# A change to a kernel

A Trainium2 kernel in raw Bass. Each change is traced through the code before it is run; then its result is given, and at the end why.

## The inputs

From the reference program:

~~~python
kernel_name = 'mk_decoder_preln_d2_seqx_r8_ce5e76'
~~~

The reference program's inputs, by name, type and shape:

~~~text
x: float32 [4, 256, 256]
ctx_512: float32 [4, 256, 64]
L0_attn_w_project: float32 [768, 256]
L0_attn_w_out: float32 [256, 256]
L0_xattn_W_k: float32 [64, 64]
L0_xattn_b_k: float32 [64]
L0_xattn_ln_gamma: float32 [256]
L0_xattn_ln_beta: float32 [256]
L0_ffn_w1: float32 [1024, 256]
L0_ffn_w2: float32 [1024, 256]
L0_ffn_w3: float32 [256, 1024]
L1_attn_Wq: float32 [256, 256]
L1_attn_Wk: float32 [256, 64]
L1_attn_Wv: float32 [256, 64]
L1_attn_Wproj: float32 [256, 256]
L1_xattn_Wq: float32 [2048, 256]
L1_xattn_w_kc_q: float32 [16, 128, 192]
L1_xattn_w_kc_kv: float32 [16, 128, 64]
L1_xattn_W_qr: float32 [16, 192, 64]
L1_xattn_W_kr: float32 [16, 64, 64]
L1_xattn_Wo: float32 [256, 2048]
L1_ffn_gate_w: float32 [32, 256]
L1_ffn_gate_bias: float32 [32]
L1_ffn_w1: float32 [32, 256, 128]
L1_ffn_w2: float32 [32, 128, 256]
L1_ffn_w3: float32 [32, 256, 128]
L1_ffn_shared_gate: float32 [256, 256]
L1_ffn_shared_up: float32 [256, 256]
L1_ffn_shared_down: float32 [256, 256]
~~~

## The kernel

This version passes the check below. Parts that the changes do not touch are left out, as marked.

~~~python
from contextlib import ExitStack
import concourse.bass as bass
from concourse import mybir
F32 = mybir.dt.float32
BF16 = mybir.dt.bfloat16
F32R = mybir.dt.float32r
U32 = mybir.dt.uint32
ALU = mybir.AluOpType
ACT = mybir.ActivationFunctionType
AX = mybir.AxisListType
P = 128
D = 256
NB = 4
SEQ = 256
KD = D // P
NT = NB * SEQ // P
NH = 16
HD = D // NH
# ... lines 19 to 26 left out
NE = 32
TOPK = 4
# ... lines 29 to 32 left out
CAP = 2 * (2 * 128 * TOPK // NE)
EC = 8
NC = NE // EC
SLOTS = EC * CAP
KS = SLOTS // P
STAGES = 6
class Steps:
    def __init__(self, eng, sem):
        self.eng, self.sem, self.done, self.shift = eng, sem, 0, 0
    def mark(self, ins):
        ins.then_inc(self.sem, 1)
        self.done += 1
    def wait(self):
        self.eng.wait_ge(self.sem, self.shift + self.done)
    def wait_apart(self, scrap):
        self.wait()
        self.eng.memset(scrap, 0.0)
    def loop(self, i, first, per):
        self.shift, self.done, self.first, self.per = i * per + first, 0, first, per
    def end(self, count, name):
        assert self.done == self.per, (name, "increments in an iteration:", self.done)
        self.shift, self.done = 0, self.first + count * self.per
# ... lines 55 to 62 left out
def build(nc, a, out):
    ctx = ExitStack()
    with ctx:
        def sb(name, shape, dt=F32):
            return ctx.enter_context(nc.sbuf_tensor(name, shape, dt))
# ... lines 68 to 74 stand in the diff
        X = sb("X", [P, NT, D])
        ident = sb("ident", [P, P])
        ident_h = sb("ident_h", [P, P], BF16)
        causal = sb("causal", [P, P])
        causal_h = sb("causal_h", [P, P], BF16)
        head_rows = sb("head_rows", [P, 8])
# ... lines 81 to 86 stand in the diff
        veps = sb("veps", [P, 2])
        rstd = sb("rstd", [P, 2])
        xns = sb("xns", [P, 2, 2, D])
        xn = xns[:, 0]
        xnTs = sb("xnTs", [P, 2, KD, SEQ])
        xnT = xnTs[:, 0]
        wqkv1 = sb("wqkv1", [P, KD, 384])
        wo1 = sb("wo1", [P, KD, D])
# ... lines 95 to 103 left out
        work = sb("work", [P, 14 * 512])
# ... lines 105 to 118 left out
        gamma = sb("gamma", [P, D])
        beta = sb("beta", [P, D])
        ctb = sb("ctb", [DC, SEQ])
        kvT = sb("kvT", [DC, SEQ])
        kvj = sb("kvj", [P, 2, DC])
        outT = sb("outT", [DC, SEQ])
# ... lines 125 to 131 stand in the diff
        s1 = w_ff[:, 0:2048].rearrange("p (k n) -> p k n", k=KD)
        s2 = w_ff[:, 2048:4096].rearrange("p (k n) -> p k n", k=KD)
        s3 = w_ff[:, 4096:6144].rearrange("p (k n) -> p k n", k=FF // P)
# ... lines 135 to 143 stand in the diff
        grcp = sb("grcp", [P, 2, 16])
        gscl = sb("gscl", [P, 2, 16])
        xq = xn
# ... lines 147 to 153 stand in the diff
        wo_x = raw[:, 8192:12288].rearrange("p (h n) -> p h n", h=NH)
        wqr = raw[0:64, 12288:15360].rearrange("p (h n) -> p h n", h=NH)
        wkr = raw[0:64, 15360:16384].rearrange("p (h n) -> p h n", h=NH)
# ... lines 157 to 160 left out
        kvr = at("kvr", [P, NT, 2, DC], 10240)
        kk = at("kk", [P, NB, 2, SEQ], 0, F32R)
        zz = at("zz", [P, 2, SEQ], 8192, F32R)
# ... lines 164 to 168 left out
        px = work[:, 3840:4864].rearrange("p (i r n) -> p i r n", i=2, r=2)
        pxT = work[:, 4864:5888].rearrange("p (i k n) -> p i k n", i=2, k=2)
# ... lines 171 to 179 stand in the diff
        su = sb("su", [P, KD, FS])
        sd = sb("sd", [P, KD, D])
        later = sb("later", [P, 128 + 32 + 64 + 16])
        before = later[:, 0:128]
# ... lines 184 to 194 stand in the diff
        gs = work[:, 1792:1824].rearrange("p (t g) -> p t g", t=NT)
        cmp_a = work[:, 1824:1952].rearrange("p (t g k) -> p t g k", t=NT, g=NG)
# ... lines 197 to 205 left out
        wrcp = work[:, 4040:4048]
        wgt = work[:, 4048:4304].rearrange("p (t e) -> p t e", t=NT)
        keep = work[:, 4304:4560].rearrange("p (t e) -> p t e", t=NT)
        posm = work[:, 4560:4816].rearrange("p (t e) -> p t e", t=NT)
# ... lines 210 to 220 left out
        setup = sem("setup")
# ... lines 222 to 225 left out
        xn_ready = sem("xn_ready")
        xnTp_ready = sem("xnTp_ready")
        xnT_ready = sem("xnT_ready")
        x_done = sem("x_done")
# ... lines 230 to 248 left out
        y_ready = sem("y_ready")
# ... lines 250 to 293 left out
        pxT_ready = sem("pxT_ready")
        cx_psum = sem("cx_psum")
# ... lines 296 to 316 stand in the diff
        ob_psum = sem("ob_psum")
        ob_ready = sem("ob_ready")
# ... lines 319 to 322 left out
        def _(sp):
            def load(dst, src, s):
                sp.dma_start(dst, src).then_inc(s, 16)
# ... lines 326 to 372 left out
            sp.wait_ge(x_done, NB * STAGES + (NC * NT // 2 if STAGES > 5 else 0))
            sp.dma_start(out.rearrange("(t p) d -> p t d", p=P), X[:]).then_inc(s_out, 16)
            sp.wait_ge(s_out, 16)
        @block.gpsimd
        def _(pool):
            pool.memset(ones[:], 1.0).then_inc(setup, 1)
# ... lines 379 to 385 stand in the diff
                                   ALU.add).then_inc(veps_s, 1)
                pool.wait_ge(veps_s, n + 1)
                pool.tensor_tensor(rstd[:], veps[:], halfneg[:], ALU.pow).then_inc(rstd_s, 1)
            def norm(n):
                rstd_of(n, 1e-5, mv_ready, veps_ready, rstd_ready)
            def attention(l):
                for u, b, j in slots():
                    v = u + 2
                    if 0 <= v < UNITS:
# ... lines 395 to 399 left out
                        for e in range(2):
                            pool.tensor_tensor(kM[:, v % 2, e, :], kT[:, (v // PAIRS) % 2, g, :],
                                               head_rows[:, 2 * pj + e:2 * pj + e + 1].to_broadcast([P, SEQ]),
                                               ALU.mult).then_inc(kM_ready[l], 1)
# ... lines 404 to 407 left out
            if STAGES > 1:
                pool.wait_ge(s_ctx, 7 * 16)
                with pool.Fori(0, NB) as b:
                    pool.tensor_copy(ctb[:].unsqueeze(1), ctxT[:, bass.ts(b, 1), :]).then_inc(ctb_ready, 1)
# ... lines 412 to 418 left out
            if STAGES > 4:
                norm(4 * NB)
                for u, b, h in cross_slots():
                    v = u + 1
                    if 0 <= v < CROSS:
# ... lines 424 to 426 left out
                        for f in range(2):
                            pool.tensor_tensor(qx_r[:, v % 2, f], qx_c[:, v % 2, f], qx_s[:, v % 2, 1 - f],
                                               ALU.add).then_inc(qx_ready, 1)
# ... lines 430 to 448 stand in the diff
            def copy_xnT(n):
                act.wait_ge(xnTp_ready, n + 1)
                act.activation(xnT[:], bank[:, 7, :].rearrange("p (k n) -> p k n", k=KD), ACT.Copy).then_inc(xnT_ready, 1)
            def attention(l):
# ... lines 453 to 466 left out
                shared = bank[:, 7, :].rearrange("p (k n) -> p k n", k=KD)
                for u, b, j in slots():
                    if 0 <= u + 1 < UNITS:
                        exps(u + 1)
                    if 0 <= u < UNITS:
# ... lines 472 to 474 left out
                        act.activation(probT[:, u % 2, 4:6, :], bank[:, 5, 0:256].rearrange("p (m n) -> p m n", m=2),
                                       ACT.Copy).then_inc(pT5_ready[l], 1)
# ... lines 477 to 504 left out
            if STAGES > 2:
# ... lines 506 to 512 left out
                with act.Fori(0, NB) as b:
                    copy_xnT(b + 2 * NB)
                    for r in range(2):
                        for c in range(2):
                            act.wait_ge(hid_psum, b * 4 + (2 * r + c + 1))
                            act.activation(gate_f[:, r, c * 512:(c + 1) * 512], bank[:, 2 * c, :], ACT.Silu,
                                           scale=wmean[:, 0:1]).then_inc(gate_ready, 1)
# ... lines 520 to 526 left out
            if STAGES > 4:
# ... lines 528 to 535 left out
                for g in range(PAIRS // 2):
                    act.wait_ge(fold_psum, NH + NH // 4 + g + 1)
                    act.activation(Cx[:, 2 * g:2 * g + 2], bank[:, g % 2, :].rearrange("p (j n) -> p j n", j=2),
                                   ACT.Copy).then_inc(fold_act, 1)
                act.wait_ge(kvrT_psum, 1)
                act.activation(kk[:, :, 0, :], bank[:, 5:7, :].rearrange("p a (b n) -> p (a b) n", b=2), ACT.Copy).then_inc(kk_lead, 1)
                copy_xnT(4 * NB)
                for u, b, h in cross_slots():
                    w = u - 4
                    if w >= 0 and w % 2 == 1:
                        j = w // 2
                        act.wait_ge(cT_psum, j + 1)
                        act.activation(cT[:, j % 2], bank[:, 2, 256:512], ACT.Copy).then_inc(cT_ready, 1)
# ... lines 549 to 557 left out
                    if 0 <= u < CROSS:
# ... lines 559 to 561 left out
                        act.activation(zz[:, u % 2], bank[:, 2, 0:SEQ], ACT.Copy).then_inc(z_ready, 1)
                    if 0 <= w < CROSS:
# ... lines 564 to 566 left out
                        act.activation(pxT[:, w % 2], bank[:, 5, :].rearrange("p (k n) -> p k n", k=2), ACT.Copy).then_inc(pxT_ready, 1)
                    if h == 8 and 0 <= b < NB - 1:
                        act.wait_ge(xnTp_ready, 4 * NB + b + 2)
# ... lines 570 to 598 stand in the diff
            dve.tensor_copy(ident_h[:], ident[:]).then_inc(casts, 1)
            dve.tensor_copy(causal_h[:], causal[:]).then_inc(casts, 1)
            dve.wait_ge(s_x, 16)
            def norm(n, b, st):
                for r in range(2):
                    st.mark(dve.bn_stats(stat[:, r, :], X[:, bass.ts(b, 2), :][:, r, :]))
                st.wait_apart(scrap[:])
                for r in range(2):
                    dve.bn_aggr(mv[:, r, :], stat[:, r, :]).then_inc(mv_ready, 1)
                dve.wait_ge(mv_ready, 2 * n + 2)
                dve.wait_ge(rstd_ready, n + 1)
                for r in range(2):
                    dve.tensor_scalar(xn[:, r, :], X[:, bass.ts(b, 2), :][:, r, :], mv[:, r, 0:1], rstd[:, r:r + 1],
                                      ALU.subtract, ALU.mult).then_inc(xn_ready, 1)
            def add_y(n, b, col, scale=None):
                dve.wait_ge(y_ready, n + 1)
                xb = X[:, bass.ts(b, 2), :]
                y = col.rearrange("p (r n) -> p r n", r=2)
                if scale is None:
                    dve.tensor_tensor(xb, y, xb, ALU.add).then_inc(x_done, 1)
                else:
                    dve.scalar_tensor_tensor(xb, y, scale, xb, ALU.mult, ALU.add).then_inc(x_done, 1)
            def attention(l, st):
                def row_max(u):
                    i = u % 2
                    for r in range(2):
                        dve.wait_ge(s_ready[l], 2 * u + r + 1)
                        n = SEQ if r else P
                        dve.tensor_reduce(nmax[:, i, 2 * r:2 * r + 2],
                                          bank[:, 2 * i + r, 0:2 * n].rearrange("p (e n) -> p e n", e=2),
                                          AX.X, ALU.max, negate=True).then_inc(max_ready[l], 1)
# ... lines 630 to 642 left out
                def rope(n, r):
                    dve.wait_ge(proj[1], 4 * n + r + 1)
                    src = bank[:, 7, 0:320].rearrange("p (h n) -> p h n", n=HD)
# ... lines 646 to 690 left out
            if STAGES > 1:
                st = Steps(dve, dve_steps[1])
                with dve.Fori(0, NB) as b:
# ... lines 694 to 719 left out
                    for r in range(2):
                        xb = X[:, bass.ts(b, 2), :][:, r, :]
# ... lines 722 to 780 left out
            if STAGES > 3:
                dve.wait_ge(s_w1, 4 * 16)
                dve.wait_ge(x_done, 3 * NB)
                attention(1, Steps(dve, dve_steps[3]))
            if STAGES > 4:
                dve.wait_ge(s_wx, 10 * 16)
                st = Steps(dve, dve_steps[4])
                src = ctxk[:].rearrange("p (b r) n -> p b r n", b=NB)
                dve.tensor_tensor(kv_c, src, cosk[:].unsqueeze(1).to_broadcast([P, NB, 2, DC]), ALU.mult).then_inc(kv_parts, 1)
                for f in range(2):
                    o = DC // 2 * f
                    dve.tensor_tensor(kv_s[:, :, :, o:o + 32], src[:, :, :, 32 - o:64 - o],
                                      sink[:, :, o:o + 32].unsqueeze(1).to_broadcast([P, NB, 2, 32]), ALU.mult).then_inc(kv_parts, 1)
                dve.wait_ge(kv_parts, 3)
                for e in range(2):
                    dve.tensor_tensor(kvr[:, :, e, :], kv_c.rearrange("p b r n -> p (b r) n"),
                                      kv_s.rearrange("p b r n -> p (b r) n"), ALU.add).then_inc(kvr_ready, 1)
                def cross_stats(b):
                    for r in range(2):
                        st.mark(dve.bn_stats(stat[:, r, :], X[:, 2 * b + r, :]))
                    st.wait()
                    for r in range(2):
                        dve.bn_aggr(mv[:, r, :], stat[:, r, :]).then_inc(mv_ready, 1)
                def cross_apply(b):
                    dve.wait_ge(mv_ready, 2 * (4 * NB + b) + 2)
                    dve.wait_ge(rstd_ready, 4 * NB + b + 1)
# ... lines 807 to 812 stand in the diff
                dve.wait_ge(kk_lead, 1)
                dve.tensor_tensor(kk[:, :, 1, :], bank[:, 5:7, :].rearrange("p a (b n) -> p (a b) n", b=2),
                                  kk[:, :, 0, :].bitcast(F32), ALU.subtract).then_inc(kk_ready, 1)
                for u, b, h in cross_slots():
                    w = u - 1
                    if 0 <= w < CROSS:
                        dve.wait_ge(sx_ready, w + 1)
                        dve.tensor_reduce(nmax[:, w % 2, 0:2], bank[:, 3 + w % 2, :].rearrange("p (r n) -> p r n", r=2),
                                          AX.X, ALU.max, negate=True).then_inc(mx_ready, 1)
                    w = u + 1
                    if w < CROSS:
# ... lines 824 to 827 left out
                        dve.tensor_tensor(qx_c[:, w % 2], q, cosq[:], ALU.mult).then_inc(qx_cs, 1)
                        dve.tensor_tensor(qx_s[:, w % 2], q, sinq[:], ALU.mult).then_inc(qx_cs, 1)
                    if 0 <= u < CROSS:
                        dve.wait_ge(z_ready, u + 1)
                        dve.tensor_tensor(zz[DC:P, u % 2], bank[DC:P, 2, 0:SEQ], zz[DC:P, u % 2].bitcast(F32),
                                          ALU.subtract).then_inc(z_split, 1)
                    w = u - 2
                    if 0 <= w < CROSS:
# ... lines 836 to 841 left out
                        st.wait()
                        dve.tensor_tensor(cn[:, j % 2, :, e * DC:(e + 1) * DC],
                                          bank[:, 6, 0:256].rearrange("p (r n) -> p r n", r=2)[:, :, e * DC:(e + 1) * DC],
                                          rsum[:, :, k:k + 1].to_broadcast([P, 2, DC]), ALU.mult).then_inc(cn_ready, 1)
                    if 0 <= b < NB - 1:
                        if h == 4:
# ... lines 848 to 871 stand in the diff
                step(dve.tensor_tensor(scb, sc, gbias[:].unsqueeze(1).to_broadcast([P, NT, NE]), ALU.add))
# ... lines 873 to 878 stand in the diff
                own = gs.unsqueeze(3).to_broadcast([P, NT, NG, NG])
                st.mark(dve.tensor_tensor(cmp_a, other, own, ALU.is_gt))
                step(dve.tensor_tensor(cmp_b, other, own, ALU.is_equal))
                step(dve.tensor_tensor(cmp_b, cmp_b, earlier.rearrange("p (g k) -> p g k", g=NG).unsqueeze(1).to_broadcast(
                    [P, NT, NG, NG]), ALU.mult))
                step(dve.tensor_tensor(cmp_a, cmp_a, cmp_b, ALU.add))
                step(dve.tensor_reduce(rank, cmp_a.rearrange("p t g k -> p (t g) k"), AX.X, ALU.add))
                step(dve.tensor_scalar(rank, rank, 2.0, None, ALU.is_lt))
# ... lines 887 to 898 stand in the diff
                                              idx_f[:, t, 0:TOPK].unsqueeze(1).to_broadcast([P, NE, TOPK]), ALU.is_equal))
# ... lines 900 to 905 stand in the diff
                    if t < NT - 1:
                        step(dve.tensor_tensor(seen[:, t], seen[:, t - 1], mask[:, t - 1], ALU.add))
                    else:
                        dve.tensor_tensor(seen[:, t], seen[:, t - 1], mask[:, t - 1], ALU.add).then_inc(mask_ready, 1)
                step(dve.tensor_tensor(wgt, sc, mask, ALU.mult))
                step(dve.tensor_reduce(wsum, wgt, AX.X, ALU.add))
# ... lines 912 to 941 stand in the diff
            mm, tr = pe.matmul, pe.transpose
            pe.wait_ge(s_const, 3 * 16)
            pe.wait_ge(casts, 2)
            def turn_xn(n, ready=None, count=None, then=None):
                pe.wait_ge(xn_ready if ready is None else ready, 2 * n + 2 if ready is None else count)
                for k in range(KD):
                    for r in range(2):
                        o = tr(bank[:, 7, k * SEQ + r * P:k * SEQ + (r + 1) * P], xn[:, r, k * P:(k + 1) * P], ident[:])
                o.then_inc(xnTp_ready, 1)
                if then:
                    then()
                pe.wait_ge(xnT_ready, n + 1)
            def attention(l):
                def score(u):
# ... lines 956 to 962 left out
                    for r in range(2):
# ... lines 964 to 967 left out
                        mm(view[:, :, n - P:n], ident_h[:], causal_h[:].unsqueeze(1).to_broadcast([P, 2, P]),
                           start=False, stop=True, skip_group_check=True).then_inc(s_ready[l], 1)
# ... lines 970 to 1067 left out
            if STAGES > 1:
                pe.wait_ge(s_ctx, 7 * 16)
                with pe.Fori(0, NB) as b:
                    pe.wait_ge(ctb_ready, b + 1)
                    for r in range(2):
                        mm(bank[:, 1, r * DC:(r + 1) * DC], ctb[:, r * P:(r + 1) * P], wk[:], start=True, stop=True,
                           skip_group_check=True)
                    mm(bank[0:DC, 0, 0:SEQ], wk[:], ctb[:], start=True, stop=True).then_inc(kv_psum, 1)
                    turn_xn(b + NB)
                    pe.wait_ge(kvj_ready, b + 1)
                    for k in range(2):
                        o = mm(bank[0:DC, 2, 0:SEQ], kvj[:, k, :], xnT[:, k, :], start=(k == 0), stop=(k == 1))
# ... lines 1080 to 1082 left out
                    for r in range(2):
                        o = mm(bank[:, 3, r * SEQ:(r + 1) * SEQ], outT[:, r * P:(r + 1) * P], kvT[:], start=True, stop=True,
# ... lines 1085 to 1091 stand in the diff
                with pe.Fori(0, NB) as b:
                    turn_xn(b + 2 * NB, xq_ready, b + 1)
                    def hidden(r):
                        for c in range(2):
                            if r == 1:
                                pe.wait_ge(hid_used, b * 4 + (c + 1))
                            for w, src in enumerate((s1, s2)):
# ... lines 1099 to 1115 left out
                    o.then_inc(y_ready, 1)
# ... lines 1117 to 1119 left out
            if STAGES > 4:
# ... lines 1121 to 1148 left out
                for u, b, h in cross_slots():
# ... lines 1150 to 1195 left out
                    if w >= 0 and w % 2 == 1:
# ... lines 1197 to 1203 left out
                        if j % PAIRS == PAIRS - 1:
                            o.then_inc(y_ready, 1)
# ... lines 1206 to 1224 left out
                    if h == 8 and 0 <= b < NB - 1:
                        pe.wait_ge(xn_ready, 2 * (4 * NB + b + 1) + 2)
                        pe.wait_ge(qx_cs, 2 * (u + 1))
                        for k in range(KD):
                            for r in range(2):
                                o = tr(bank[:, u % 2, k * SEQ + r * P:k * SEQ + (r + 1) * P],
                                       xns[:, (b + 1) % 2, r, k * P:(k + 1) * P], ident[:])
# ... lines 1232 to 1279 stand in the diff
                        for e in range(EC):
                            for k in range(KD):
                                o = mm(bank[:, 4 + w, e * CAP:(e + 1) * CAP],
# ... lines 1283 to 1304 stand in the diff
           L1_xattn_w_kc_q, L1_xattn_w_kc_kv, L1_xattn_W_qr, L1_xattn_W_kr, L1_xattn_Wo, L1_ffn_gate_w,
           L1_ffn_gate_bias, L1_ffn_w1, L1_ffn_w2, L1_ffn_w3, L1_ffn_shared_gate, L1_ffn_shared_up, L1_ffn_shared_down):
# ... lines 1307 to 1324 left out
        np.broadcast_to(np.arange(NE, dtype=f), (P, NE)),
        np.broadcast_to(np.arange(CAP, dtype=f), (P, CAP)),
# ... lines 1327 to 1337 left out
    def rows(w, k):
# ... lines 1339 to 1363 left out
~~~

## The check

Each version is built for the chip and then run in the instruction-level simulator with its race detector on. The run must end, and the outputs must be finite and agree with the reference within bounds. A version can fail by a data race, a semaphore race, a deadlock, NaN or inf, wrong values, a read of memory that it has not written, or a refusal by the build. The simulator fills memory that was never written with NaN and refuses most reads of bytes that still belong to an earlier tile.

## Change 1, to the kernel above

~~~diff
--- before.py
+++ after.py
@@ -68,7 +68,7 @@
         def sem(name):
             return ctx.enter_context(nc.semaphore(name))
         room = (nc.sbuf_base + 31) // 32 * 32
-        sb("shared_room", [P, 4096])
+        sb("shared_room", [P, 4096 + 8])
         def at(name, shape, start, dt=F32):
             return nc.alloc_sbuf_tensor_at(name, shape, dt, offset=room + start)
         bank = ctx.enter_context(nc.psum_tensor("bank", [P, 8, 512], F32))
@@ -81,6 +81,7 @@
         ones = sb("ones", [P, P])
         halfneg = sb("halfneg", [P, 2])
         epsilons = sb("epsilons", [P, 4])
+        many_halves = sb("many_halves", [P, 2, NT])
         scrap = sb("scrap", [P, 1])
         stat = sb("stat", [P, 2, 6])
         mv = sb("mv", [P, 2, 2])
@@ -125,7 +126,9 @@
         simn = work[:, 0:512].rearrange("p (r n) -> p r n", r=2)
         simg = work[:, 512:1024].rearrange("p (r n) -> p r n", r=2)
         prob_x = work[:, 1024:1536].rearrange("p (r n) -> p r n", r=2)
-        early = sb("early", [P, 2 * EC * 768])
+        early_at = (nc.sbuf_base + 31) // 32 * 32 - room
+        early = at("early", [P, 2 * EC * 768], early_at)
+        sb("early_room", [P, 2 * EC * 768 + 8])
         wqkv0 = early[:, 0:1536].rearrange("p (k n) -> p k n", k=KD)
         wo0 = early[:, 1536:2048].rearrange("p (k n) -> p k n", k=KD)
         w_ff = early[:, 2048:2048 + 6144]
@@ -135,9 +138,9 @@
         Aq = early[:, 0:6144].rearrange("p (h k n) -> p h k n", h=NH, k=KD)
         Gq = early[0:HC, 6144:10240].rearrange("p (m e n) -> p m e n", m=2 * NH, e=2)
         Cx = early[:, 10240:12288].rearrange("p (j n) -> p j n", j=PAIRS)
-        hot = early[:, 0:4096].rearrange("p (t n) -> p t n", t=NT)
-        hotw = early[:, 4096:8192].rearrange("p (t n) -> p t n", t=NT)
-        hotT = early[:, 8192:12288].rearrange("p (t k n) -> p t k n", t=NT, k=KS)
+        hot = [at(f"hot{i}", [P, NT, SLOTS], early_at + i * NT * SLOTS * 4, F32R) for i in range(2)]
+        hotT = at("hotT", [P, NT, KS, P], early_at + 2 * NT * SLOTS * 4, F32R)
+        xm = early[:, 8192:8192 + NT * D].rearrange("p (t n) -> p t n", t=NT)
         wabs = sb("wabs", [P, 3])
         wmean = sb("wmean", [P, 3])
         gmax = sb("gmax", [P, 2, 16])
@@ -147,7 +150,9 @@
         gate_f = work[:, 0:2048].rearrange("p (r n) -> p r n", r=2)
         hid = work[:, 2048:4096].rearrange("p (r n) -> p r n", r=2)
         hidT = work[:, 4096:6144].rearrange("p (r m n) -> p r m n", r=2, m=8)
-        raw = sb("raw", [P, 16384])
+        raw_at = (nc.sbuf_base + 31) // 32 * 32 - room
+        raw = at("raw", [P, 16384], raw_at)
+        sb("raw_room", [P, 16384 + 8])
         wq_x = raw[:, 0:4096].rearrange("p (h n) -> p h n", h=NH)
         wcq = raw[:, 4096:7168].rearrange("p (h n) -> p h n", h=NH)
         wckv = raw[:, 7168:8192].rearrange("p (h n) -> p h n", h=NH)
@@ -171,9 +176,14 @@
         cn = work[:, 5888:6400].rearrange("p (i r n) -> p i r n", i=2, r=2)
         cT = work[:, 6400:6912].rearrange("p (i n) -> p i n", i=2)
         ew = raw[:, 0:12288].rearrange("p (i w n) -> p i w n", i=2, w=3)
-        XN = raw[:, 12288:14336].rearrange("p (t n) -> p t n", t=NT)
-        bufT = raw[:, 14336:15360].rearrange("p (k n) -> p k n", k=KD)
-        ob = raw[:, 15360:16384].rearrange("p (k n) -> p k n", k=KS)
+        XN = [at(f"XN{i}", [P, NT, D], raw_at + (12288 + i * NT * D) * 4, F32R) for i in range(2)]
+        ob = [at(f"ob{i}", [P, KS, D], i * KS * D * 4, F32R) for i in range(2)]
+        xmT = at("xmT", [P, NB, KD, SEQ], 2 * KS * D * 4)
+        wslot = sb("wslot", [P, KS])
+        mstat = sb("mstat", [P, NT, 6])
+        mmv = sb("mmv", [P, NT, 2])
+        mveps = sb("mveps", [P, NT])
+        mrstd = sb("mrstd", [P, NT])
         gw = sb("gw", [P, KD, NE])
         gbias = sb("gbias", [P, NE])
         sg = sb("sg", [P, KD, FS])
@@ -184,11 +194,11 @@
         iota_e = later[:, 128:160]
         iota_s = later[:, 160:224]
         earlier = later[:, 224:240]
-        sh_g = work[:, 0:512].rearrange("p (f n) -> p f n", f=2)
-        sh_h = work[:, 512:1024].rearrange("p (f n) -> p f n", f=2)
+        sh_g = work[:, 4816:5840].rearrange("p (i f n) -> p i f n", i=2, f=2)
+        sh_h = work[:, 5840:6864].rearrange("p (i f n) -> p i f n", i=2, f=2)
+        bufT = work[:, 4816:5840].rearrange("p (k n) -> p k n", k=KD)
         h_g = work[:, 0:512]
         h_T = work[:, 512:1024]
-        lg = sb("lg", [P, NT, NE])
         sc = work[:, 1024:1280].rearrange("p (t e) -> p t e", t=NT)
         scb = work[:, 1280:1536].rearrange("p (t e) -> p t e", t=NT)
         top_g = work[:, 1536:1792].rearrange("p (g n) -> p g n", g=NT * NG)
@@ -296,21 +306,32 @@
         cn_ready = sem("cn_ready")
         cT_psum = sem("cT_psum")
         cT_ready = sem("cT_ready")
-        xn_kept = sem("xn_kept")
+        mmv_ready = sem("mmv_ready")
+        mveps_ready = sem("mveps_ready")
+        mrstd_ready = sem("mrstd_ready")
+        xm_ready = sem("xm_ready")
+        xmT_psum = sem("xmT_psum")
+        xmT_ready = sem("xmT_ready")
+        XN_lead = sem("XN_lead")
+        XN_trail = sem("XN_trail")
         lg_psum = sem("lg_psum")
-        lg_ready = sem("lg_ready")
         sh_psum = sem("sh_psum")
+        shy_psum = sem("shy_psum")
+        weights_ready = sem("weights_ready")
+        ws_psum = sem("ws_psum")
+        ws_ready = sem("ws_ready")
+        ob_lead = sem("ob_lead")
+        hotT_even = sem("hotT_even")
+        hotT_odd = sem("hotT_odd")
         shg_ready = sem("shg_ready")
         shh_ready = sem("shh_ready")
         esig_ready = sem("esig_ready")
         mask_ready = sem("mask_ready")
         pos_psum = sem("pos_psum")
         hot_ready = sem("hot_ready")
-        hotw_ready = sem("hotw_ready")
         gat_psum = sem("gat_psum")
         buf_ready = sem("buf_ready")
         hotT_psum = sem("hotT_psum")
-        hotT_ready = sem("hotT_ready")
         eh_psum = sem("eh_psum")
         eg_ready = sem("eg_ready")
         eh_ready = sem("eh_ready")
@@ -379,7 +400,9 @@
             pool.memset(halfneg[:], -0.5).then_inc(setup, 1)
             pool.memset(epsilons[:, 0:2], 1e-5).then_inc(setup, 1)
             pool.memset(epsilons[:, 2:4], 1e-6).then_inc(setup, 1)
-            pool.wait_ge(setup, 4)
+            pool.memset(many_halves[:, 0], -0.5).then_inc(setup, 1)
+            pool.memset(many_halves[:, 1], 1e-5).then_inc(setup, 1)
+            pool.wait_ge(setup, 6)
             def rstd_of(n, eps, mv_s, veps_s, rstd_s):
                 pool.wait_ge(mv_s, 2 * (n + 1))
                 pool.tensor_tensor(veps[:], mv[:, :, 1], epsilons[:, 0:2] if eps == 1e-5 else epsilons[:, 2:4],
@@ -430,19 +453,16 @@
                     if h == 4 and 0 <= b < NB - 1:
                         norm(4 * NB + b + 1)
             if STAGES > 5:
-                with pool.Fori(0, NB) as b:
-                    norm(b + 5 * NB)
-                    pool.wait_ge(xn_ready, b * 2 + (10 * NB + 2))
-                    pool.tensor_copy(XN[:, bass.ts(b, 2), :], xn[:]).then_inc(xn_kept, 1)
-                for c in range(NC):
-                    for t in range(NT):
-                        pool.wait_ge(hot_ready, NT * c + t + 1)
-                        if c > 0:
-                            pool.wait_ge(hotT_psum, NT * (c - 1) + t + 1)
-                        pool.tensor_tensor(hotw[:, t].rearrange("p (e n) -> p e n", e=EC),
-                                           hot[:, t].rearrange("p (e n) -> p e n", e=EC),
-                                           wgt[:, t, c * EC:(c + 1) * EC].unsqueeze(2).to_broadcast([P, EC, CAP]),
-                                           ALU.mult).then_inc(hotw_ready, 1)
+                pool.wait_ge(mmv_ready, NT)
+                pool.tensor_tensor(mveps[:], mmv[:, :, 1], many_halves[:, 1], ALU.add).then_inc(mveps_ready, 1)
+                pool.wait_ge(mveps_ready, 1)
+                pool.tensor_tensor(mrstd[:], mveps[:], many_halves[:, 0], ALU.pow).then_inc(mrstd_ready, 1)
+                for b in range(NB):
+                    pool.wait_ge(xm_ready, 2 * b + 2)
+                    pool.wait_ge(XN_lead, b + 1)
+                    ts = slice(2 * b, 2 * b + 2)
+                    pool.tensor_tensor(XN[1][:, ts, :], xm[:, ts, :], XN[0][:, ts, :].bitcast(F32),
+                                       ALU.subtract).then_inc(XN_trail, 1)
         @block.scalar
         def _(act):
             act.preload_act_table(ACT.Exp)
@@ -570,29 +590,35 @@
                         act.activation(xnTs[:, (b + 1) % 2], bank[:, u % 2, :].rearrange("p (k n) -> p k n", k=KD),
                                        ACT.Copy).then_inc(xnT_ready, 1)
             if STAGES > 5:
+                for b in range(NB):
+                    ts = slice(2 * b, 2 * b + 2)
+                    act.wait_ge(xmT_psum, b + 1)
+                    act.activation(xmT[:, b], bank[:, 6 + b % 2, :].rearrange("p (k n) -> p k n", k=KD), ACT.Copy).then_inc(xmT_ready, 1)
+                    act.activation(XN[0][:, ts, :], xm[:, ts, :], ACT.Copy).then_inc(XN_lead, 1)
+                act.wait_ge(lg_psum, 1)
+                act.activation(scb, bank[:, 0, 0:NT * NE].rearrange("p (t e) -> p t e", t=NT), ACT.Exp, scale=-1.0).then_inc(esig_ready, 1)
                 act.preload_act_table(ACT.Silu)
-                with act.Fori(0, NB) as b:
-                    copy_xnT(b + 5 * NB)
-                    act.wait_ge(lg_psum, b + 1)
-                    act.activation(lg[:, bass.ts(b, 2), :], bank[:, 0, 0:2 * NE].rearrange("p (r e) -> p r e", r=2),
-                                   ACT.Copy).then_inc(lg_ready, 1)
+                for b in range(NB):
                     act.wait_ge(sh_psum, b + 1)
-                    act.activation(sh_g, bank[:, 1, :].rearrange("p (f n) -> p f n", f=2), ACT.Silu).then_inc(shg_ready, 1)
-                act.preload_act_table(ACT.Exp)
-                act.wait_ge(lg_ready, NB)
-                act.activation(scb, lg[:], ACT.Exp, scale=-1.0).then_inc(esig_ready, 1)
-                act.preload_act_table(ACT.Silu)
+                    if b >= 2:
+                        act.wait_ge(shh_ready, b - 1)
+                    act.activation(sh_g[:, b % 2], bank[:, 1 + 2 * (b % 2), :].rearrange("p (f n) -> p f n", f=2), ACT.Silu).then_inc(shg_ready, 1)
+                act.wait_ge(gat_psum, 1)
+                act.activation(bufT, bank[:, 0:2, :], ACT.Copy).then_inc(buf_ready, 1)
                 for c in range(NC):
-                    act.wait_ge(gat_psum, c + 1)
-                    act.activation(bufT, bank[:, 0:2, :], ACT.Copy).then_inc(buf_ready, 1)
-                    for t in range(NT):
-                        act.wait_ge(hotT_psum, NT * c + t + 1)
-                        act.activation(hotT[:, t], bank[:, 2 + t % 2, :].rearrange("p (k n) -> p k n", k=KS),
-                                       ACT.Copy).then_inc(hotT_ready, 1)
                     act.wait_ge(eh_psum, c + 1)
                     act.activation(h_g, bank[:, 4, :], ACT.Silu).then_inc(eg_ready, 1)
+                    for t in range(0, NT, 2):
+                        act.wait_ge(hotT_psum, NT * c + t + 1)
+                        act.activation(hotT[:, t], bank[:, 2, :].rearrange("p (k n) -> p k n", k=KS), ACT.Copy).then_inc(hotT_even, 1)
                     act.wait_ge(ob_psum, c + 1)
-                    act.activation(ob, bank[:, 6:8, :].rearrange("p a (k n) -> p (a k) n", k=2), ACT.Copy).then_inc(ob_ready, 1)
+                    act.wait_ge(ws_ready, 2 * (c + 1))
+                    for s in range(KS):
+                        act.activation(ob[0][:, s, :], bank[:, 6 + s // 2, (s % 2) * D:(s % 2 + 1) * D], ACT.Copy,
+                                       scale=wslot[:, s:s + 1]).then_inc(ob_lead, 1)
+                    if c + 1 < NC:
+                        act.wait_ge(gat_psum, c + 2)
+                        act.activation(bufT, bank[:, 0:2, :], ACT.Copy).then_inc(buf_ready, 1)
         @block.vector
         def _(dve):
             dve.wait_ge(s_const, 3 * 16)
@@ -807,6 +833,13 @@
                     for r in range(2):
                         dve.tensor_scalar(xns[:, b % 2, r, :], X[:, 2 * b + r, :], mv[:, r, 0:1], rstd[:, r:r + 1],
                                           ALU.subtract, ALU.mult).then_inc(xn_ready, 1)
+                def expert_stats(tiles):
+                    dve.wait_ge(x_done, 4 * NB + tiles[-1] // 2 + 1)
+                    for t in tiles:
+                        st.mark(dve.bn_stats(mstat[:, t, :], X[:, t, :]))
+                    st.wait()
+                    for t in tiles:
+                        dve.bn_aggr(mmv[:, t, :], mstat[:, t, :]).then_inc(mmv_ready, 1)
                 dve.wait_ge(x_done, 4 * NB)
                 cross_stats(0)
                 cross_apply(0)
@@ -848,24 +881,32 @@
                             cross_stats(b + 1)
                         if h == 6:
                             cross_apply(b + 1)
+                    if STAGES > 5 and b == NB and h == 0:
+                        expert_stats(range(0, NT - 2))
                     if b >= 1 and h == 3:
                         dve.wait_ge(y_ready, 3 * NB + b)
                         xb = X[:, 2 * b - 2:2 * b, :]
                         dve.tensor_tensor(xb, bank[:, 7, :].rearrange("p (r n) -> p r n", r=2), xb, ALU.add).then_inc(x_done, 1)
             if STAGES > 5:
                 dve.wait_ge(s_wm, 6 * 16)
+                expert_stats(range(NT - 2, NT))
                 st = Steps(dve, dve_steps[5])
-                with dve.Fori(0, NB) as b:
-                    st.loop(b, 0, 2)
-                    dve.wait_ge(x_done, b + (4 * NB + 1))
-                    norm(b + 5 * NB, b, st)
-                    dve.wait_ge(shg_ready, b + 1)
-                    dve.tensor_tensor(sh_h, bank[:, 2, :].rearrange("p (f n) -> p f n", f=2), sh_g, ALU.mult).then_inc(shh_ready, 1)
-                    add_y(b + 4 * NB, b, bank[:, 3, :])
-                st.end(NB, "shared expert")
+                dve.wait_ge(mmv_ready, NT)
+                dve.wait_ge(mrstd_ready, 1)
+                for t in range(NT):
+                    dve.tensor_scalar(xm[:, t, :], X[:, t, :], mmv[:, t, 0:1], mrstd[:, t:t + 1], ALU.subtract,
+                                      ALU.mult).then_inc(xm_ready, 1)
                 def step(ins):
                     st.mark(ins)
                     st.wait()
+                def shared_hidden(b):
+                    dve.wait_ge(shg_ready, b + 1)
+                    dve.tensor_tensor(sh_h[:, b % 2], bank[:, 2 + 3 * (b % 2), :].rearrange("p (f n) -> p f n", f=2),
+                                      sh_g[:, b % 2], ALU.mult).then_inc(shh_ready, 1)
+                def shared_add(b):
+                    dve.wait_ge(shy_psum, b + 1)
+                    dve.tensor_tensor(X[:, 2 * b:2 * b + 2, :], bank[:, 6 + b % 2, :].rearrange("p (r n) -> p r n", r=2),
+                                      X[:, 2 * b:2 * b + 2, :], ALU.add).then_inc(x_done, 1)
                 dve.wait_ge(esig_ready, 1)
                 step(dve.tensor_scalar_add(scb, scb, 1.0))
                 step(dve.reciprocal(sc, scb))
@@ -873,6 +914,7 @@
                 for g in range(NT * NG):
                     st.mark(dve.max(top_g[:, g, :], scb[:, g // NG, EG * (g % NG):EG * (g % NG + 1)]))
                 st.wait()
+                shared_hidden(0)
                 step(dve.tensor_tensor(gs, top_g.rearrange("p (t g) n -> p t g n", t=NT)[:, :, :, 0],
                                        top_g.rearrange("p (t g) n -> p t g n", t=NT)[:, :, :, 1], ALU.add))
                 other = gs.unsqueeze(2).to_broadcast([P, NT, NG, NG])
@@ -887,12 +929,15 @@
                 step(dve.tensor_tensor(tmp_e.rearrange("p t (g n) -> p (t g) n", g=NG),
                                        scb.rearrange("p t (g n) -> p (t g) n", g=NG),
                                        rank.unsqueeze(2).to_broadcast([P, NT * NG, EG]), ALU.mult))
+                shared_hidden(1)
                 for t in range(NT):
                     st.mark(dve.max(top_e[:, t, :], tmp_e[:, t, :]))
                 st.wait()
                 for t in range(NT):
                     st.mark(dve.max_index(idx_u[:, t, :], top_e[:, t, :], tmp_e[:, t, :]))
                 st.wait()
+                shared_add(0)
+                shared_hidden(2)
                 step(dve.tensor_copy(idx_f, idx_u[:]))
                 for t in range(NT):
                     st.mark(dve.tensor_tensor(pick[:, t], iota_e.unsqueeze(2).to_broadcast([P, NE, TOPK]),
@@ -900,6 +945,8 @@
                 st.wait()
                 st.mark(dve.tensor_reduce(mask, pick, AX.X, ALU.add))
                 st.wait()
+                shared_add(1)
+                shared_hidden(3)
                 st.mark(dve.memset(seen[:, 0], 0.0))
                 st.wait()
                 for t in range(1, NT):
@@ -912,30 +959,54 @@
                 step(dve.tensor_scalar_add(wsum, wsum, 1e-20))
                 step(dve.reciprocal(wrcp, wsum))
                 step(dve.tensor_scalar_mul(wrcp, wrcp, 2.0))
-                step(dve.tensor_tensor(wgt, wgt, wrcp.unsqueeze(2).to_broadcast([P, NT, NE]), ALU.mult))
+                dve.tensor_tensor(wgt, wgt, wrcp.unsqueeze(2).to_broadcast([P, NT, NE]), ALU.mult).then_inc(weights_ready, 1)
                 dve.wait_ge(pos_psum, 1)
                 pos = bank[:, 4, 0:NT * NE].rearrange("p (t e) -> p t e", t=NT)
                 step(dve.scalar_tensor_tensor(keep, pos, float(CAP), mask, ALU.is_lt, ALU.mult))
                 step(dve.scalar_tensor_tensor(posm, pos, 1.0, keep, ALU.add, ALU.mult))
                 step(dve.tensor_scalar_add(posm, posm, -1.0))
+                shared_add(2)
+                shared_add(3)
+                def one_hot(c, t):
+                    if c >= 2:
+                        dve.wait_ge(hotT_psum, NT * (c - 2) + t + 1)
+                    dve.tensor_tensor(hot[c % 2][:, t].rearrange("p (e n) -> p e n", e=EC),
+                                      iota_s.unsqueeze(1).to_broadcast([P, EC, CAP]),
+                                      posm[:, t, c * EC:(c + 1) * EC].unsqueeze(2).to_broadcast([P, EC, CAP]),
+                                      ALU.is_equal).then_inc(hot_ready, 1)
+                for t in range(NT):
+                    one_hot(0, t)
                 for c in range(NC):
-                    for t in range(NT):
-                        if c > 0:
-                            dve.wait_ge(hotw_ready, NT * (c - 1) + t + 1)
-                        if c > 0 and t == 0:
-                            dve.wait_ge(gat_psum, c)
-                        dve.tensor_tensor(hot[:, t].rearrange("p (e n) -> p e n", e=EC),
-                                          iota_s.unsqueeze(1).to_broadcast([P, EC, CAP]),
-                                          posm[:, t, c * EC:(c + 1) * EC].unsqueeze(2).to_broadcast([P, EC, CAP]),
-                                          ALU.is_equal).then_inc(hot_ready, 1)
+                    if c == 0:
+                        for t in range(NT):
+                            one_hot(1, t)
+                    dve.wait_ge(ws_psum, c + 1)
+                    for e in range(2):
+                        rows = slice(CAP * e, CAP * (e + 1))
+                        ws = bank[rows, 2, 0:KS * EC].rearrange("p (s n) -> p s n", s=KS)
+                        for s in range(KS):
+                            o = dve.tensor_copy(wslot[rows, s:s + 1], ws[:, s, 2 * s + e:2 * s + e + 1])
+                        o.then_inc(ws_ready, 1)
                     dve.wait_ge(eg_ready, c + 1)
                     dve.tensor_tensor(h_T, bank[:, 5, :], h_g, ALU.mult).then_inc(eh_ready, 1)
+                    for t in range(1, NT, 2):
+                        dve.wait_ge(hotT_psum, NT * c + t + 1)
+                        dve.tensor_copy(hotT[:, t], bank[:, 3, :].rearrange("p (k n) -> p k n", k=KS)).then_inc(hotT_odd, 1)
+                    dve.wait_ge(ws_ready, 2 * (c + 1))
+                    for s in range(KS):
+                        dve.wait_ge(ob_lead, KS * c + 2 * (s // 2) + 2)
+                        dve.scalar_tensor_tensor(ob[1][:, s, :], bank[:, 6 + s // 2, (s % 2) * D:(s % 2 + 1) * D],
+                                                 wslot[:, s:s + 1], ob[0][:, s, :].bitcast(F32), ALU.mult,
+                                                 ALU.subtract).then_inc(ob_ready, 1)
                     for q in range(NT // 2):
                         n = c * (NT // 2) + q
+                        if c + 2 < NC:
+                            one_hot(c + 2, 2 * q)
+                            one_hot(c + 2, 2 * q + 1)
                         dve.wait_ge(ey_psum, n + 1)
                         xb = X[:, 2 * q:2 * q + 2, :]
                         dve.wait_ge(x_done, 6 * NB + max(0, n - 3))
-                        dve.tensor_tensor(xb, bank[:, 0 + n % 2, :].rearrange("p (r n) -> p r n", r=2), xb,
+                        dve.tensor_tensor(xb, bank[:, 6 + n % 2, :].rearrange("p (r n) -> p r n", r=2), xb,
                                           ALU.add).then_inc(x_done, 1)
         @block.tensor
         def _(pe):
@@ -1085,7 +1156,7 @@
                                skip_group_check=True)
                     o.then_inc(sim_ready, 1)
             if STAGES > 2:
-                pe.wait_ge(setup, 4)
+                pe.wait_ge(setup, 6)
                 pe.wait_ge(wabs_ready, 3)
                 mm(bank[:, 6, 0:3], ones[:], wabs[:], start=True, stop=True).then_inc(wmean_psum, 1)
                 pe.wait_ge(sign_ready, 4)
@@ -1232,48 +1303,89 @@
                         o.then_inc(xnTp_ready, 1)
             if STAGES > 5:
                 pe.wait_ge(s_wm, 6 * 16)
-                with pe.Fori(0, NB) as b:
-                    turn_xn(b + 5 * NB)
-                    for r in range(2):
+                def turn_xm(b):
+                    pe.wait_ge(xm_ready, 2 * b + 2)
+                    if b >= 2:
+                        pe.wait_ge(xmT_ready, b - 1)
+                    for k in range(KD):
+                        for r in range(2):
+                            o = tr(bank[:, 6 + b % 2, k * SEQ + r * P:k * SEQ + (r + 1) * P],
+                                   xm[:, 2 * b + r, k * P:(k + 1) * P], ident[:])
+                    o.then_inc(xmT_psum, 1)
+                def logits(b):
+                    pe.wait_ge(xmT_ready, b + 1)
+                    for r in range(2):
+                        t = 2 * b + r
                         for k in range(KD):
-                            o = mm(bank[:, 0, r * NE:(r + 1) * NE], xnT[:, k, r * P:(r + 1) * P], gw[:, k, :],
+                            o = mm(bank[:, 0, t * NE:(t + 1) * NE], xmT[:, b, k, r * P:(r + 1) * P], gw[:, k, :],
                                    start=(k == 0), stop=(k == KD - 1), skip_group_check=True)
-                    o.then_inc(lg_psum, 1)
+                    if b == NB - 1:
+                        o.then_inc(lg_psum, 1)
+                def shared_in(b):
+                    if b >= 2:
+                        pe.wait_ge(shg_ready, b - 1)
+                        pe.wait_ge(shh_ready, b - 1)
                     for w, src in enumerate((sg, su)):
                         for f in range(2):
                             for k in range(KD):
-                                o = mm(bank[:, 1 + w, f * SEQ:(f + 1) * SEQ], src[:, k, f * P:(f + 1) * P], xnT[:, k, :],
+                                o = mm(bank[:, (1, 2, 3, 5)[2 * (b % 2) + w], f * SEQ:(f + 1) * SEQ],
+                                       src[:, k, f * P:(f + 1) * P], xmT[:, b, k, :],
                                        start=(k == 0), stop=(k == KD - 1), skip_group_check=True)
                     o.then_inc(sh_psum, 1)
+                def shared_out(b):
                     pe.wait_ge(shh_ready, b + 1)
+                    if b >= 2:
+                        pe.wait_ge(x_done, 5 * NB + b - 1)
                     for r in range(2):
                         for f in range(2):
-                            o = mm(bank[:, 3, r * D:(r + 1) * D], sh_h[:, f, r * P:(r + 1) * P], sd[:, f, :],
+                            o = mm(bank[:, 6 + b % 2, r * D:(r + 1) * D], sh_h[:, b % 2, f, r * P:(r + 1) * P], sd[:, f, :],
                                    start=(f == 0), stop=(f == 1), skip_group_check=True)
-                    o.then_inc(y_ready, 1)
+                    o.then_inc(shy_psum, 1)
+                turn_xm(0)
+                for b in range(NB):
+                    if b + 1 < NB:
+                        turn_xm(b + 1)
+                    logits(b)
+                shared_in(0)
+                shared_in(1)
+                pe.wait_ge(xmT_ready, NB)
+                shared_out(0)
+                shared_in(2)
+                shared_out(1)
+                shared_in(3)
                 pe.wait_ge(mask_ready, 1)
                 mm(bank[:, 4, 0:NT * NE], before, mask.rearrange("p t e -> p (t e)"), start=True, stop=False)
                 mm(bank[:, 4, 0:NT * NE], ones[:], seen.rearrange("p t e -> p (t e)"), start=False,
                    stop=True).then_inc(pos_psum, 1)
+                shared_out(2)
+                shared_out(3)
+                def gather(c, k):
+                    if k == 0:
+                        if c > 0:
+                            pe.wait_ge(buf_ready, c)
+                        else:
+                            pe.wait_ge(XN_lead, NB)
+                            pe.wait_ge(XN_trail, NB)
+                            pe.wait_ge(esig_ready, 1)
+                    for t in range(NT):
+                        pe.wait_ge(hot_ready, NT * c + t + 1)
+                        for part in range(2):
+                            o = mm(bank[:, k, :], XN[part][:, t, k * P:(k + 1) * P], hot[c % 2][:, t, :],
+                                   start=(t == 0 and part == 0), stop=(t == NT - 1 and part == 1))
+                    if k == KD - 1:
+                        o.then_inc(gat_psum, 1)
+                for k in range(KD):
+                    gather(0, k)
                 for c in range(NC):
                     i = c % 2
+                    pe.wait_ge(weights_ready, 1)
                     if c > 0:
-                        pe.wait_ge(x_done, 6 * NB + 4 * c)
-                    else:
-                        pe.wait_ge(xn_kept, NB)
-                    for t in range(NT):
-                        pe.wait_ge(hot_ready, NT * c + t + 1)
-                        for k in range(KD):
-                            o = mm(bank[:, k, :], XN[:, t, k * P:(k + 1) * P], hot[:, t, :], start=(t == 0), stop=(t == NT - 1))
-                    o.then_inc(gat_psum, 1)
-                    for t in range(NT):
-                        n = NT * c + t
-                        pe.wait_ge(hotw_ready, n + 1)
-                        if n >= 2:
-                            pe.wait_ge(hotT_ready, n - 1)
-                        for k in range(KS):
-                            o = tr(bank[:, 2 + t % 2, k * P:(k + 1) * P], hotw[:, t, k * P:(k + 1) * P], ident[:])
-                        o.then_inc(hotT_psum, 1)
+                        pe.wait_ge(hotT_even, NT // 2 * c)
+                    for s in range(KS):
+                        for t in range(NT):
+                            o = mm(bank[:, 2, s * EC:(s + 1) * EC], hot[i][:, t, s * P:(s + 1) * P].bitcast(F32),
+                                   wgt[:, t, c * EC:(c + 1) * EC], start=(t == 0), stop=(t == NT - 1), skip_group_check=True)
+                    o.then_inc(ws_psum, 1)
                     pe.wait_ge(buf_ready, c + 1)
                     pe.wait_ge(experts_in[i], 16 * 3 * (c // 2 + 1))
                     for w in range(2):
@@ -1283,22 +1395,41 @@
                                        ew[:, i, w, (KD * e + k) * FE:(KD * e + k + 1) * FE], bufT[:, k, e * CAP:(e + 1) * CAP],
                                        start=(k == 0), stop=(k == KD - 1), skip_group_check=True)
                     o.then_inc(eh_psum, 1)
+                    for t in range(NT):
+                        if t == 0:
+                            pe.wait_ge(ws_ready, 2 * (c + 1))
+                        elif t >= 2 and t % 2 == 0:
+                            pe.wait_ge(hotT_even, NT // 2 * c + t // 2)
+                        elif t >= 3:
+                            pe.wait_ge(hotT_odd, NT // 2 * c + t // 2)
+                        elif c > 0:
+                            pe.wait_ge(hotT_odd, NT // 2 * c)
+                        for k in range(KS):
+                            o = tr(bank[:, 2 + t % 2, k * P:(k + 1) * P], hot[i][:, t, k * P:(k + 1) * P].bitcast(F32), ident[:])
+                        o.then_inc(hotT_psum, 1)
+                    if c + 1 < NC:
+                        gather(c + 1, 0)
                     pe.wait_ge(eh_ready, c + 1)
+                    pe.wait_ge(x_done, 6 * NB + c * (NT // 2))
                     for e in range(EC):
                         s, half = e // 2, CAP * (e % 2)
                         o = mm(bank[half:half + CAP, 6 + s // 2, (s % 2) * D:(s % 2 + 1) * D], h_T[:, e * CAP:(e + 1) * CAP],
                                ew[:, i, 2, e * D:(e + 1) * D], start=True, stop=True, skip_group_check=True)
                     o.then_inc(ob_psum, 1)
-                    pe.wait_ge(ob_ready, c + 1)
-                    pe.wait_ge(hotT_ready, NT * (c + 1))
+                    if c + 1 < NC:
+                        gather(c + 1, 1)
+                    pe.wait_ge(ob_ready, KS * (c + 1))
+                    pe.wait_ge(hotT_even, NT // 2 * (c + 1))
+                    pe.wait_ge(hotT_odd, NT // 2 * (c + 1))
                     for q in range(NT // 2):
                         n = c * (NT // 2) + q
                         if q >= 2:
                             pe.wait_ge(x_done, 6 * NB + n - 1)
                         for r in range(2):
                             for s in range(KS):
-                                o = mm(bank[:, n % 2, r * D:(r + 1) * D], hotT[:, 2 * q + r, s, :], ob[:, s, :],
-                                       start=(s == 0), stop=(s == KS - 1), skip_group_check=True)
+                                for part in range(2):
+                                    o = mm(bank[:, 6 + n % 2, r * D:(r + 1) * D], hotT[:, 2 * q + r, s, :], ob[part][:, s, :],
+                                           start=(s == 0 and part == 0), stop=(s == KS - 1 and part == 1), skip_group_check=True)
                         o.then_inc(ey_psum, 1)
 def kernel(x, ctx_512, L0_attn_w_project, L0_attn_w_out, L0_xattn_W_k, L0_xattn_b_k, L0_xattn_ln_gamma, L0_xattn_ln_beta,
            L0_ffn_w1, L0_ffn_w2, L0_ffn_w3, L1_attn_Wq, L1_attn_Wk, L1_attn_Wv, L1_attn_Wproj, L1_xattn_Wq,
~~~

### Trace

1. The diff, in order:
- `early` and `raw` become `at(...)` tensors inside `early_room`/`raw_room`. `many_halves`, `wslot`, `mstat`, `mmv`, `mveps`, `mrstd` are added and `lg` goes.
- `hot` is doubled as F32R and `hotT` is F32R. `xm` lies on `hotT`'s first half. `XN` and `ob` become lead/trail F32R pairs, and `xmT` lies in the shared room. `sh_g` and `sh_h` move within `work`, and `bufT` moves from `raw` into `work`.
- Semaphores: 15 are added and 4 removed.
- Pool: two more `setup` increments, one rstd for all tiles, the XN trail.
- ACT: xmT, XN lead, Exp from bank 0, Silu of banks 1/3, `bufT`, even `hotT`, ob lead.
- DVE: `expert_stats`, `xm`, `shared_hidden`/`shared_add` interleaved with routing, `one_hot`, `wslot`, odd `hotT`, ob trail.
- PE: the matching reordering, with expert outputs in banks 6/7.

2. Constants: NT=8, NB=4, CAP=64, EC=8, NC=4, SLOTS=512, KS=4.

3. Space. Each `_room` carries 8 extra floats, 32 bytes, enough for rounding up by at most 31. `hot` takes floats 0..8191 of `early`, `hotT` 8192..12287; the region holds 12288. `XN` takes raw 12288..16383, beside `ew` at 0..12287. `ob` takes shared bytes 0..8191 and `xmT` 8192..16383 of 16384. New small tensors and padding come to under 600 bytes; the loss of `lg` frees 1024. Space does not grow.

4. Stats. `expert_stats(range(0, 6))` waits x_done 16+5//2+1=19. The cross adds for batches 0..2 are issued at b=1,2,3, before b=NB,h=0, so the wait is reachable. The second call waits 20 and runs before `st` is rebound, so it counts on the stage-4 semaphore. Eight `bn_aggr` give mmv_ready 8, which both Pool and DVE await. `many_halves[:, 1]` is 1e-5, the epsilon of the old `norm`. `setup` reaches 6 and both printed waits say 6.

5. xm and its readers. DVE writes `xm` over old Gq bytes. Are cross reads still open? The last cross add waited y_ready, and `expert_stats(range(6, 8))` waits x_done 20, so the cross pass's PE work precedes it. `turn_xm(2)` reuses bank 6 after xmT_ready 1. `hotT` later overwrites `xm`; Pool is its slowest reader. PE's `gather` waits XN_trail 4, and hotT_psum follows it in PE order, so both `hotT` writers are ordered behind Pool's reads.

6. Shared expert banks. `shared_in(0)` uses 1,2; (1) uses 3,5; (2) waits shg_ready 1 and shh_ready 1; (3) waits 2. `sh_g[:, 0]` is rewritten by ACT after shh_ready 1. Can DVE overwrite `sh_h[:, 0]` while `shared_out(0)` reads it? `shared_add(0)`, which waits shy_psum 1, stands before `shared_hidden(2)`; `shared_add(1)` likewise stands before (3). `shared_out(0)` uses bank 6 after xmT_ready 4; (2) waits x_done 21, (3) waits 22.

7. Deadlock in that stage? PE runs out0, in2, out1, in3, mask wait, pos, out2, out3. DVE runs hidden0, hidden1, add0, hidden2, add1, hidden3, mask, pos wait, add2, add3. Each DVE wait names PE work preceding its partner's block: add1 needs out1, which needs shh_ready 2. The mask comes after hidden3, whose in3 PE issues before its mask wait. No cycle.

8. Gather. PE's gather(0,0) waits esig_ready before overwriting bank 0. Bank 1's last ACT read, Silu for b=2, precedes shg_ready 4, then hidden3, then hot_ready. `bufT` covers `sh_g`; gat_psum 1 follows hot_ready, itself after hidden3. For c+1, buf_ready c+1 protects banks 0 and 1; ACT rewrites `bufT` only after gat_psum c+2, which PE issues after the expert-in matmuls of c.

9. Slot weights. Slot row 64e+j of block s belongs to expert 2s+e; the code reads column `2 * s + e`. The ws matmul into bank 2 for c>0 waits hotT_even 4c, and transposes wait ws_ready 2(c+1) before overwriting. The four start groups run to completion one after another, so no bit clear breaks an open sum. Only the last of four `wslot` copies increments: does that cover the first three? The Trainium skill states that VectorE's queue is strict FIFO and that an engine-attached increment fires at completion; its warning is about a consumer with no semaphore. Here ACT and DVE both wait ws_ready. The next chunk's `wslot` rewrite follows ob_lead 4(c+1) and DVE's own reads, with ey_psum behind them.

10. hotT. t=2 waits even 4c+1, t=3 waits odd 4c+1, t=7 waits odd 4c+3; t=1 of c>0 waits odd 4c. Banks 2 and 3 each have one evacuating engine here. Rewrites of `hotT` at c+1 need hotT_psum of c+1, issued after the output matmuls of c.

11. Output banks. PE writes ob into 6/7 after x_done 24+4c, so all adds of earlier chunks are done. Might ACT and DVE read one bank together, the PSUM collision of the Trainium skill? DVE's wait is 4c+2 for s=0,1 and 4c+4 for s=2,3, so ACT has left each bank first. The ey matmuls wait ob_ready 4(c+1). For n=2, x_done 25 means add 0 is done; the last, n=15, waits 38.

12. X. Add n waits 24+max(0,n-3): n=4 waits 25, exactly add 0 on the same rows. The final count is 24+16=40, SP's target.

13. hot reuse. `one_hot(2, t)` waits hotT_psum t+1, after gather(0) and the ws matmul in PE order. It is issued in c=0's q loop, and gather(2,0) is needed in PE's c=1. gather(1,0) uses tiles made before ws_psum 1. No cycle. `h_T` and `h_g` are renewed only after the next eh_psum, which follows eh_ready.

14. Values. Trail is `xm` minus lead for `XN` and product minus lead for `ob`; `hot` holds exact 0/1. Weighting moved from the mask to the slot output, with unfilled slots at weight 0. Dropped tokens have posm −1 and match no slot.

15. Operands. Pool touches only SBUF. ACT Copy with a [P,1] scale is a new pairing; ScalarE takes per-partition scales, and Silu with `wmean[:, 0:1]` is printed. F32R operands are written by ops whose output tile is F32R, with both matmul sides F32R; the fp32 matmuls use `.bitcast(F32)`. SP's load waits are left out, so whether one depends on `ob_ready`, now four per chunk, is not shown.

16. Forecast: no fault is found. The riskiest access is the ACT/DVE sharing of banks 6/7, closed by `dve.wait_ge(ob_lead, KS * c + 2 * (s // 2) + 2)`. Residual doubt lies in the unseen SP waits and builder rules. The version should pass.

Verdict before the run: it passes the check (chance of passing: 79 in 100).

### Result

The version passed the check.

## Why change 1 passed

A near version failed with a data race:

~~~text
PsumBankConflict: PSUM bank conflict (core 0): DVE READ(bank) and the earlier Activation READ(bank) both use PSUM bank 6, partitions 0-31, and nothing orders them: the earlier instruction is Activation instruction #746 and engine DVE is only synchronized with Activation instructions through #745.
Prior Instruction I-2269 : ACT Activation out=[dt.float32r@ob0_64_set+256:[[1024, 128], [1, 256]]] in=[dt.float32@bank_set+3328:[[4096, 128], [1, 256]], 0, dt.float32@wslot_set+1:[[4, 128], [1, 1]], 0] func=ActivationFunctionType.Copy  update:S[ob_lead]++1
[cut]
~~~

From that version to this one:

~~~diff
--- before.py
+++ after.py
@@ -995,5 +995,5 @@
                     dve.wait_ge(ws_ready, 2 * (c + 1))
                     for s in range(KS):
-                        dve.wait_ge(ob_lead, KS * c + s + 1)
+                        dve.wait_ge(ob_lead, KS * c + 2 * (s // 2) + 2)
                         dve.scalar_tensor_tensor(ob[1][:, s, :], bank[:, 6 + s // 2, (s % 2) * D:(s % 2 + 1) * D],
                                                  wslot[:, s:s + 1], ob[0][:, s, :].bitcast(F32), ALU.mult,
~~~

The easiest place to break is banks 6 and 7 at the end of each chunk. ACT scales the bank into `ob[0]` and DVE reads the same bank again for `ob[1]`. Bank `6 + s // 2` holds slices s=0,1 in 6 and s=2,3 in 7.

The line that keeps it right is `dve.wait_ge(ob_lead, KS * c + 2 * (s // 2) + 2)`. DVE waits for 4c+2 before s=0,1 and 4c+4 before s=2,3, so ACT has finished both its reads of a bank before DVE starts there. ACT on bank 7 may still overlap DVE on bank 6.

The near version waited `KS * c + s + 1`. For s=0 that is 4c+1, which covers only ACT's first slice. The message names the next one: input `bank_set+3328` is 6*512+256, output `ob0_64_set+256`, scale `wslot_set+1`, so s=1 in bank 6. DVE was synchronized through #745 and the conflict is with #746, matching one increment too few. The DVE instruction is cut; it is likely the s=0 `scalar_tensor_tensor`.

The values were ordered either way; the bank was not. The Trainium skill's PSUM page gives the rule: two engines on one bank and quadrant collide even when both read and the columns are disjoint, as measured on trn2. This kernel on a chip: not run.

The trace in hindsight. Step 11 decided it: it asked whether ACT and DVE could read one bank together and closed that with the counts 4c+2 and 4c+4, which the near version's message confirms as the risk. Recounted: 15 semaphores added and 4 removed, 19 and 20 for `expert_stats`, 25 and 38 for the output waits, 40 for SP's target. Steps 15 and 16 left the unseen SP waits and the builder's rules open; the pass settles both for the build and the simulator only.

To carry over. When a change makes two engines read the same PSUM bank and quadrant in slices, and nothing orders the first engine's later slices behind the second's reads, count the wait by bank rather than by slice: the second engine must wait until the first has finished every slice in that bank and quadrant, even if both only read.
